# A change to a kernel

A Trainium2 kernel in raw Bass. Each change is traced through the code before it is run; then its result is given, and at the end why.

## The inputs

From the reference program:

~~~python
kernel_name = 'mk_xattn_ffn_d1_seqx_r4_2a1544'
~~~

The reference program's inputs, by name, type and shape:

~~~text
x: float32 [16, 100, 512]
ctx_2048: float32 [16, 361, 512]
L0_xattn_Wq: float32 [512, 512]
L0_xattn_bq: float32 [512]
L0_xattn_Wkv: float32 [512, 1024]
L0_xattn_bkv: float32 [1024]
L0_xattn_Wp: float32 [512, 512]
L0_xattn_bp: float32 [512]
L0_ffn_w13: float32 [2816, 512]
L0_ffn_w2: float32 [512, 1408]
L0_ffn_norm_w: float32 [1408]
~~~

## The kernel

This version passes the check below. Parts that the changes do not touch are left out, as marked.

~~~python
from contextlib import ExitStack
import numpy as np
# ... lines 3 to 9 stand in the diff
P = 128
TOK, C, KEYS, H, HD = 1600, 512, 5776, 16, 32
FF = 1408
NK = C // P
NF = FF // P
NT = -(-TOK // P)
LAST = TOK - (NT - 1) * P
FULL = NT - 1
NU = -(-KEYS // P)
ULAST = KEYS - (NU - 1) * P
KP = NU * P
GH = 4
NG = H // GH
GC = GH * HD
PAIRT = 2 * FULL + 1
NA = H // 2 * PAIRT
PHASE = GH // 2 * PAIRT
PARTS = 3
# ... lines 28 to 33 stand in the diff
CW = [min(CHUNK, KEYS - c) for c in range(0, KEYS, CHUNK)]
NC_ = len(CW)
ODD_HEAD_AT, EVEN_HEAD_AT = [1, 3, 5, 6, 8], [13, 14, 16, 18, 20]
OUT_AT = 11
# ... lines 38 to 44 stand in the diff
DEEP = 4
W2_SPLIT = [(0, 4), (4, 8), (8, NF)]
RING = 4
MAGIC = 12582912.0
LN255 = float(np.log(255.0))
EPS = 1e-5
F16_UNIT = float(2.0 ** 24)
# ... lines 52 to 58 left out
STEP_OF_UNIT = plan_units()
# ... lines 60 to 67 left out
class Chain:
    def __init__(self, eng, sem):
        self.eng, self.sem, self.n = eng, sem, 0
    def mark(self, ins):
        self.n += 1
        ins.then_inc(self.sem, 1)
    def sync(self):
        self.eng.wait_ge(self.sem, self.n)
    def link(self, ins):
        self.mark(ins)
        self.sync()
def build(nc, x, ctxt, ctxl, Wq, bq, Wkv, bkv, Wp, bp, w13T, w2T, norm_w, eye, Qd, Kd, Vd, Od, out):
    ctx = ExitStack()
    with ctx:
        def sb(name, shape, dt):
            return ctx.enter_context(nc.sbuf_tensor(name, shape, dt))
# ... lines 84 to 107 stand in the diff
            return scope.enter_context(nc.sbuf_tensor(name, [P] + shape, dt))[:]
# ... lines 109 to 118 stand in the diff
        for r in (1, 0, 2):
            KT[r] = tmp(f"KT{r}", [KEYS], BF16)
        QT = ring("QT", 3, [NT * P], BF16)
        with ExitStack() as early:
            WQ = tmp("WQ", [NK, C], F32, early)
            XT = ring("XT", 2, [C], F32, early)
            XN = ring("XN", 2, [C], F32, early)
            XNT = ring("XNT", 2, [NK, P], F32, early)
            QF = tmp("QF", [H, HD], F32, early)
            QG = tmp("QG", [H, HD], F32, early)
            QS = ring("QS", 2, [H, P], BF16, early)
            BQ = tmp("BQ", [C], F32, early)
        S = ring("S", 2, [KP], F32)
# ... lines 132 to 138 stand in the diff
        stage.close()
        stage = ExitStack()
        ctx.enter_context(stage)
        WP = tmp("WP", [NK, C], F32, stage)
# ... lines 143 to 146 left out
        W13 = tmp("W13", [NK, WPARTS, 2 * FF], F32R, stage)
        W2 = tmp("W2", [NF, WPARTS, C], F32R, stage)
        XIF = tmp("XIF", [NK, P], F32R, stage)
# ... lines 150 to 156 stand in the diff
        Y = tmp("Y", [C], F32, stage)
        XI = ring("XI", 2, [C], BF16, stage)
        XIT = tmp("XIT", [NK, P], BF16, stage)
        TG = tmp("TG", [FF], F32, stage)
        G = tmp("G", [FF], F32, stage)
        IQ = tmp("IQ", [FF], BF16, stage)
        IQT = tmp("IQT", [NF, P], BF16, stage)
        YO = ring("YO", 2, [C], F32, stage)
# ... lines 165 to 172 stand in the diff
        M = {n: sem(n) for n in names}
        s_ct = [sem(f"s_ct{r}") for r in range(RING)]
        s_kt = [sem(f"s_kt{r}") for r in range(3)]
        s_qt = [sem(f"s_qt{r}") for r in range(3)]
        s_tr = [sem(f"s_tr{r}") for r in range(2)]
        s_vq = [sem(f"s_vq{r}") for r in range(3)]
        block = ctx.enter_context(nc.Block())
        x_v = x
        wkv_v = Wkv.rearrange("(k p) c -> p k c", p=P)
        def unit_rows(u):
            return ULAST if u == NU - 1 else P
        def unit_bank(g, u):
            if g == 0 or STEP_OF_UNIT[g, u] < 0:
                return (PO if u % 2 else PK)[:, 0:2 * GC]
            half = g * NU + u - first_of_step(g, u)
            return PK[:, half * 2 * GC:(half + 1) * 2 * GC]
# ... lines 189 to 193 left out
        def last_of_step(g, u):
            a, b = UNITS[STEP_OF_UNIT[g, u]][-1]
            return a * NU + b
        def stored_v(kb):
            return (kb - NBT) // 2 + 1
# ... lines 199 to 207 stand in the diff
                k = g * NU + u
                n = unit_rows(u)
                if k >= RING:
                    sp.wait_ge(M["s_ku"], k - RING + 1)
# ... lines 212 to 224 stand in the diff
                    sp.dma_start(Kd[g, KEYS - ULAST:KEYS], KS[0:ULAST, full]).then_inc(M["s_kl"], 16)
# ... lines 226 to 245 stand in the diff
                    sp.wait_ge(M["s_xn"], t - 1)
                if t < FULL:
# ... lines 248 to 252 left out
            def load_head(h, piece):
# ... lines 254 to 264 left out
                sp.dma_start_transpose(KT[h % 3][:, c0:c0 + w].rearrange("p (a n) -> p a n", a=1),
                                       Kd[h // GH, c0:c0 + w, h % GH, :]).then_inc(s_kt[h % 3], 16)
            load_x(0)
            load_wg(0)
            for u in range(RING):
                load_unit(0, u)
            sp.dma_start(ident[:, :], eye).then_inc(M["s_w"], 16)
# ... lines 272 to 277 stand in the diff
                if t + 3 < NT:
                    load_x(t + 3)
                while nxt < min(NU, NB * t + 10):
                    load_unit(0, nxt)
                    nxt += 1
                if t == NT - 1:
                    load_wg(1)
                    for u in UNITS[-1]:
# ... lines 286 to 295 stand in the diff
                sp.dma_start(Od[:, 2 * HD * p:2 * HD * (p + 1)].rearrange("(t p) c -> p t c", p=P),
                             AO[p % 2]).then_inc(M[f"s_ao{p % 2}"], 16)
            def load_w13(k, e):
                cols = slice(e * 2 * FF // WSP, (e + 1) * 2 * FF // WSP)
                sp.dma_start(W13F[:, k, cols], w13T[k * P:(k + 1) * P, cols]).then_inc(M[f"f_w{k % 2}"], 16)
# ... lines 301 to 306 stand in the diff
            for i in range(NA):
                p, j = divmod(i, PAIRT)
                for g, u in UNITS.get(i + 3, []):
                    if u == 0:
                        load_wg(g)
# ... lines 312 to 321 stand in the diff
                    k = i - WP_AT
                    sp.dma_start(WP[:, k, :], Wp[k * P:(k + 1) * P, :]).then_inc(M["f_c"], 16)
                if i == WP_AT:
                    sp.dma_start(BP, bp.partition_broadcast(P)).then_inc(M["f_c"], 16)
# ... lines 326 to 329 left out
                    load_head(2 * p + 1, ODD_HEAD_AT.index(j))
                if j in EVEN_HEAD_AT and p + 1 < H // 2:
                    load_head(2 * p + 2, EVEN_HEAD_AT.index(j))
# ... lines 333 to 341 stand in the diff
                    load_w13(k, e)
            sp.wait_ge(M["s_pv"], NA)
# ... lines 344 to 388 left out
        def _(pe):
            def unit(g, u, slices=range(NK)):
                k = g * NU + u
                n = unit_rows(u)
                if 0 in slices:
                    pe.wait_ge(s_ct[k % RING], 16 * (k // RING + 1))
                    if u == 0:
                        pe.wait_ge(M["s_wg"], 16 * (g + 1))
                        pe.wait_ge(M["s_wg1"], 16 * (g + 1))
# ... lines 398 to 408 stand in the diff
            def x_transpose(t):
                pe.wait_ge(M["s_xn"], t + 1)
                if t:
                    pe.wait_ge(M["s_tpe"], t)
                for c in range(NK):
                    last = pe.transpose(PS[0][:, c * P:(c + 1) * P], XN[t % 2][:, c * P:(c + 1) * P], ident[:, :])
                last.then_inc(M["s_tp"], 1)
            x_transpose(0)
            for t in range(NT):
# ... lines 418 to 420 left out
                for c in range(NK):
                    last = pe.matmul(PS[1][:, 0:C], XNT[t % 2][:, c, :], WQ[:, c, :],
# ... lines 423 to 430 left out
            def scores(i, c):
# ... lines 432 to 439 left out
                for f in range(0, CW[c], 512):
                    w = min(512, CW[c] - f)
                    for h, q0, r, p0 in segs:
                        last = pe.matmul(PS[n % 2][p0:p0 + r, f:f + w], QT[h % 3][0:PARTS * HD, q0:q0 + r],
                                         KT[h % 3][0:PARTS * HD, c * CHUNK + f:c * CHUNK + f + w],
                                         start=True, stop=True)
                last.then_inc(M["s_qk"], 1)
            def values(i, part):
                _, segs = tile_of(i)
                g = i // PHASE
                h = segs[0][0] % GH
                w = HD * len(segs)
# ... lines 452 to 460 stand in the diff
                                     VI[g % 2][:, u, h * HD:h * HD + w], start=(u == 0), stop=(u == NU - 1))
                last.then_inc(M["s_pv"] if part == NPV - 1 else M["s_pvp"], 1)
# ... lines 463 to 472 left out
            def transposes(t):
# ... lines 474 to 478 left out
                for c in range(NK):
                    last = pe.transpose(PO[:, c * P:c * P + n], OL[t % 2][0:n, c * P:(c + 1) * P], ident[0:n, 0:n])
                last.then_inc(M["f_tp"], 1)
            def expand(t, half):
# ... lines 483 to 487 left out
                for f in range(0, FF, 512):
                    w = min(512, FF - f)
                    for c in range(NK):
                        if t == 0 and half == 0 and f == 0:
                            pe.wait_ge(M["f_lo"], c + 1)
                        for a in range(WPARTS):
                            last = pe.matmul(PS[half][0:n, f:f + w], XIF[:, c, 0:n],
# ... lines 495 to 501 stand in the diff
                if s < NT:
# ... lines 503 to 508 left out
                    for c in range(NK):
                        last = pe.matmul(PK[0:n, :], OT[:, c, 0:n], WP[:, c, :], start=(c == 0), stop=(c == NK - 1))
# ... lines 511 to 515 left out
                if 0 <= s - 3:
# ... lines 517 to 524 left out
                    for k in range(NF):
                        for a in range(WPARTS):
                            last = pe.matmul(PK[0:n, :], IQF[:, k, 0:n], W2[:, k, a, :],
# ... lines 528 to 534 left out
        def _(act):
            def unit_out(g, u):
                k = g * NU + u
                n = unit_rows(u)
                kb = g * NBT + u // NB
# ... lines 540 to 556 stand in the diff
                act.activation(sd[:, t % 2, 0:1], mv[:, t % 2, 1:2], ACT.Sqrt).then_inc(M["s_act"], 1)
            def x_transposed(t):
                act.wait_ge(M["s_tp"], t + 1)
                if t >= 2:
                    act.wait_ge(M["s_q"], t - 1)
# ... lines 562 to 567 left out
            for t in range(NT):
                if t + 2 < NT:
                    x_sqrt(t + 2)
                if t + 1 < NT:
# ... lines 572 to 577 stand in the diff
                j = i % PAIRT
                act.wait_ge(M["s_pv"], i + 1)
# ... lines 580 to 590 left out
            for i in range(NA + LAG - 1):
                if i < NA:
                    act.wait_ge(M["s_mx"], i + 1)
# ... lines 594 to 603 stand in the diff
                if n < NK:
                    act.wait_ge(M[f"f_w{n % 2}"], 16 * WSP * (n // 2 + 1))
                    w, f = W13[:, n:n + 1], W13F[:, n:n + 1]
                else:
                    act.wait_ge(M["f_w2"], 16)
                    lo, hi = W2_SPLIT[n - NK]
# ... lines 610 to 643 left out
        @block.vector
# ... lines 645 to 694 stand in the diff
                j = t % 2
                v.wait_ge(M[f"s_x{j}"], 16 * (t // 2 + 1) + (16 if t == FULL else 0))
                link(v.bn_stats(st[:, j, 0:6], XT[j]))
                link(v.bn_aggr(mv[:, j, :], st[:, j, 0:6]))
                v.tensor_scalar(mv[:, j, 1:2], mv[:, j, 1:2], EPS, None, ALU.add).then_inc(M["s_sd"], 1)
# ... lines 700 to 703 left out
                v.tensor_scalar(XN[j], XT[j], mv[:, j, 0:1], sd[:, j, 1:2], ALU.subtract, ALU.mult).then_inc(M["s_xn"], 1)
# ... lines 705 to 709 left out
            for t in range(NT):
# ... lines 711 to 715 left out
                v.wait_ge(M["s_q"], t + 1)
                qf = QF.rearrange("p h d -> p (h d)")
                v.tensor_tensor(qf, PS[1][:, 0:C], BQ, ALU.add).then_inc(M["s_qe"], 1)
                v.wait_ge(M["s_qe"], t + 1)
# ... lines 720 to 726 stand in the diff
                if t >= 2:
                    v.wait_ge(M[f"s_qd{j}"], 16 * (t // 2))
                v.tensor_scalar(QS[j][:, :, 0:PARTS * HD].rearrange("p h (a d) -> p h a d", a=PARTS),
                                QG.unsqueeze(2).to_broadcast([P, H, PARTS, HD]), -MAGIC, None,
                                ALU.add).then_inc(M["s_qs"], 1)
                if t == NBT - 1:
                    finish(batch(0, t))
            for m in range(2):
                sl = slice(m * LAST, (m + 1) * LAST)
# ... lines 736 to 748 stand in the diff
                v.memset(S[a][:, KEYS:KP], PAD_SCORE).then_inc(M["s_pad"], 1)
            for i in range(NA):
# ... lines 751 to 755 left out
                for c in range(NC_):
# ... lines 757 to 764 left out
                    if c == 1:
                        if i in v_step_of:
                            v_step(v_step_of[i])
                        if i % PAIRT == 4 and i > PAIRT:
                            pr = i // PAIRT - 1
# ... lines 770 to 777 stand in the diff
                if n < NK:
                    w, f = W13[:, n:n + 1], W13F[:, n:n + 1]
                else:
                    lo, hi = W2_SPLIT[n - NK]
# ... lines 782 to 857 left out
                    split_lo(NK + s)
# ... lines 859 to 938 stand in the diff
                gp.wait_ge(M["s_rz"], p + 1)
                r = RZ[:, p * PAIRT:(p + 1) * PAIRT]
                for m in range(2):
# ... lines 942 to 949 stand in the diff
                if part == 0:
                    gp.wait_ge(s_tr[i % 2], 16 * (i // 2 + 1))
                if i >= 2:
                    gp.wait_ge(*((M["s_pv"], i - 1) if part == NPV - 1 else (M["s_pvp"], (NPV - 1) * (i - 2) + part + 1)))
                gp.tensor_copy(PT[i % 2][:, 2 * t0:2 * t1, :].rearrange("p (t b) q -> p t b q", b=2),
                               PP[i % 2][:, t0:t1, :].bitcast(U8).rearrange("p t (q b) -> p t b q", b=2)).then_inc(M["s_un"], 1)
            def split_w13(k):
                w = W13[:, k]
                gp.wait_ge(M[f"f_w{k % 2}"], 16 * WSP * (k // 2 + 1))
                gp.tensor_scalar(w[:, 0, :], W13F[:, k, :], 1.0, 0.0, ALU.mult, ALU.add).then_inc(M["f_hi"], 1)
# ... lines 960 to 982 stand in the diff
            for _, work, args in sorted(todo, key=lambda w: w[0]):
                work(*args)
            normalise(H // 2 - 1)
            gp.wait_ge(M["f_c"], 16 * (NK + 1))
# ... lines 987 to 1017 left out
def kernel(x, ctx_2048, L0_xattn_Wq, L0_xattn_bq, L0_xattn_Wkv, L0_xattn_bkv, L0_xattn_Wp, L0_xattn_bp,
# ... lines 1019 to 1023 left out
    arrays = {
# ... lines 1025 to 1027 left out
        "Wq": f(L0_xattn_Wq), "bq": f(L0_xattn_bq), "Wkv": f(L0_xattn_Wkv), "bkv": f(L0_xattn_bkv),
        "Wp": f(L0_xattn_Wp), "bp": f(L0_xattn_bp),
# ... lines 1030 to 1041 stand in the diff
    build(nc, *args, *scratch, out)
    r = run_bass_kernel_spmd(nc, [arrays], core_ids=[0])
    return r.results[0]["out"].reshape(16, TOK // 16, C)
~~~

## The check

Each version is built for the chip and then run in the instruction-level simulator with its race detector on. The run must end, and the outputs must be finite and agree with the reference within bounds. A version can fail by a data race, a semaphore race, a deadlock, NaN or inf, wrong values, a read of memory that it has not written, or a refusal by the build. The simulator fills memory that was never written with NaN and refuses most reads of bytes that still belong to an earlier tile.

## Change 1, to the kernel above

~~~diff
--- before.py
+++ after.py
@@ -3,7 +3,7 @@
 import concourse.bass as bass
 from concourse import mybir
 F32, BF16, F16 = mybir.dt.float32, mybir.dt.bfloat16, mybir.dt.float16
-U8, U16, F32R = mybir.dt.uint8, mybir.dt.uint16, mybir.dt.float32r
+I8, U8, U16, F32R = mybir.dt.int8, mybir.dt.uint8, mybir.dt.uint16, mybir.dt.float32r
 ALU = mybir.AluOpType
 ACT = mybir.ActivationFunctionType
 X = mybir.AxisListType.X
@@ -28,6 +28,8 @@
 WPARTS = 2
 PV_PART = (0, 12, 24, 36, NU)
 NPV = len(PV_PART) - 1
+VT_LO = (0, 16, 32)
+K_CAST, K_SPLIT, K_STORE = 1, 2, 3
 LAG = 4
 PAD_SCORE = 1.0e30
 CHUNK = 1536
@@ -38,7 +40,6 @@
 NB = 4
 BATCH = [list(range(b, min(b + NB, NU))) for b in range(0, NU, NB)]
 NBT = len(BATCH)
-V_BY_DVE = NBT // 2
 WSP = 4
 WP_AT = (NG - 1) * PHASE + 4
 EARLY_W = {0: WP_AT + NK, 1: NA - PAIRT + 2}
@@ -84,24 +85,24 @@
         def sem(name):
             return ctx.enter_context(nc.semaphore(name))
         ident = sb("ident", [P, P], F32)
-        bkv_b = sb("bkv_b", [P, 2, 2, GC], F32)
+        e0 = sb("e0", [P, P], F32)
+        bk_b = sb("bk_b", [P, 2, GC], F32)
+        BV = sb("BV", [P, NG], F32)
+        SV = sb("SV", [P, NG], F32)
+        VMX = sb("VMX", [P, 2, NBT], F32)
+        VS3 = sb("VS3", [P, 2, 3], F32)
         SQN = sb("SQN", [P, NT, H], F32)
         SQP = sb("SQP", [P, H // 2], F32)
-        SVB = sb("SVB", [P, C], F32)
         ZB = sb("ZB", [P, NA], F32)
         RZ = sb("RZ", [P, NA], F32)
-        VM = sb("VM", [P, GC], F32)
-        VT = sb("VT", [P, GC], F32)
-        VA = sb("VA", [P, GC], F32)
-        VR = sb("VR", [P, GC], F32)
         MN = sb("MN", [P, 2, NC_], F32)
-        MS = sb("MS", [P, 2, NC_], F32)
-        L255 = sb("L255", [P, NC_], F32)
+        MS = sb("MS", [P, 2, 1], F32)
+        MJ = sb("MJ", [P, NC_], F32)
         st = sb("st", [P, 2, 8], F32)
         mv = sb("mv", [P, 2, 2], F32)
         sd = sb("sd", [P, 2, 2], F32)
         am = sb("am", [P, 3, H], F32)
-        kam = sb("kam", [P, 3, NB * GH], F32)
+        kam = sb("kam", [P, 2, 2, NB * GH], F32)
         sc = sb("sc", [P, DEEP, 16], F32)
         stage = ExitStack()
         def tmp(name, shape, dt, scope=stage):
@@ -109,10 +110,14 @@
         def ring(name, n, shape, dt, scope=stage):
             return [tmp(f"{name}{r}", shape, dt, scope) for r in range(n)]
         CT = ring("CT", RING, [NK, P], F32)
-        KVB = ring("KVB", 2, [2, NB, GC], F32)
+        KB = ring("KB", 2, [NB, GH, HD + 1], F32)
+        VS = ring("VS", 2, [NB * P], F32)
+        KI = tmp("KI", [NB, GC], I8)
         KD = tmp("KD", [NB, GC], F32)
+        KE = tmp("KE", [NB, GC], F32)
         KS = tmp("KS", [NB, GH, P], BF16)
-        VQ = ring("VQ", 3, [NB, GC], F32)
+        VQ = ring("VQ", 3, [NB * P], F32)
+        VB = ring("VB", 2, [NB * P], BF16)
         WG = tmp("WG", [NK, 2, GC], F32)
         VI = [tmp("VI0", [NU, GC], BF16)]
         KT = [None] * 3
@@ -132,7 +137,7 @@
         Pr = ring("Pr", 2, [NU // 2, P, 2], U8)
         PP = ring("PP", 2, [NU // 2, P], U16)
         with ExitStack() as early:
-            VF = tmp("VF", [NU, GC], F32, early)
+            VF = tmp("VF", [KP], F32, early)
         PT = ring("PT", 2, [NU, P], U16)
         VI.append(tmp("VI1", [NU, GC], BF16))
         AO = ring("AO", 2, [NT, 2 * HD], F32)
@@ -150,7 +155,7 @@
         IQF = tmp("IQF", [NF, P], F32R, stage)
         WN = tmp("WN", [FF], F32, stage)
         OL = ring("OL", 2, [C], F32, stage)
-        OL2 = SVB[:]
+        OL2 = tmp("OL2", [C], F32, stage)
         OT = tmp("OT", [NK, P], F32, stage)
         XB = tmp("XB", [C], F32, stage)
         X1 = ring("X1", DEEP, [C], F32, stage)
@@ -165,8 +170,8 @@
         PS = [ctx.enter_context(nc.psum_tensor(f"PS{i}", [P, CHUNK], F32)) for i in range(2)]
         PO = ctx.enter_context(nc.psum_tensor("PO", [P, C], F32))
         PK = ctx.enter_context(nc.psum_tensor("PK", [P, C], F32))
-        names = """cst s_x0 s_x1 s_w s_sd s_xn s_tp s_tpe s_q s_qe s_qs s_qd0 s_qd1 s_wg s_wg1 s_bk0 s_bk1 s_ku s_kve s_kb
-                   s_kr s_kq s_kd s_kl s_kp s_vd0 s_vd1 s_vmf s_var s_vr s_vi s_vi0 s_qk s_ev s_mx s_exp s_pad s_pvp s_pv s_pve s_rz
+        names = """cst s_x0 s_x1 s_w s_sd s_xn s_tp s_tpe s_q s_qe s_qs s_qd0 s_qd1 s_wg s_wg1 s_bk0 s_bk1 s_bv s_ku s_kve
+                   s_kr s_kn s_ki s_kc s_k6 s_k8 s_kh s_kd s_kl s_kp s_vd0 s_vd1 s_vr s_vt s_vg s_vi s_wp s_qk s_ev s_mx s_exp s_pad s_pvp s_pv s_pve s_rz
                    s_nrm s_un s_ao0 s_ao1 s_dve s_act s_pool
                    f_ol0 f_ol1 f_ol2 f_ola f_tp f_tpe f_pr f_x1 f_xb f_xba f_sd1 f_sd1d f_xi f_xit
                    f_up0 f_up f_rl f_g f_ss f_sd2 f_sd2d f_gw f_iq f_iqt f_dn f_yo f_out0 f_out1 f_w0 f_w1 f_w2 f_hi f_lo f_c f_wn f_fsc f_xif f_iqf""".split()
@@ -199,9 +204,12 @@
         dve_batches = {}
         for g in range(1, NG):
             for b, us in enumerate(BATCH):
-                dve_batches.setdefault(STEP_OF_UNIT[g, us[-1]] + 3, []).append((g, b))
+                dve_batches.setdefault(STEP_OF_UNIT[g, us[-1]] + 2, []).append((g, b))
         v_step_of = {STEP_OF_UNIT[g, NU - 1] + 4: g for g in range(1, NG)}
-        v_loads = {STEP_OF_UNIT[g, NU - 1] + 4 + b: (g, b) for g in range(1, NG) for b in range(NBT)}
+        v_loads = {}
+        for g in range(1, NG):
+            for b in range(NBT):
+                v_loads.setdefault(STEP_OF_UNIT[g, NU - 1] + 4 + b // 2, []).append((g, b))
         @block.sync
         def _(sp):
             def load_unit(g, u):
@@ -212,13 +220,14 @@
                 sp.dma_start(CT[k % RING][:, :, 0:n], ctxl if u == NU - 1 else ctxt[u]).then_inc(s_ct[k % RING], 16)
             def store_v(g, b):
                 kb, us = g * NBT + b, BATCH[b]
-                sp.wait_ge(M["s_kb"], kb + 1)
-                sp.dma_start(Vd[(g - 1) * NU + us[0]:(g - 1) * NU + us[-1] + 1].rearrange("u p c -> p u c"),
-                             KVB[kb % 2][:, 1, 0:len(us), :]).then_inc(M[f"s_vd{kb % 2}"], 16)
+                sp.wait_ge(M["s_kve"], g * NU + us[-1] + 1)
+                sp.dma_start(Vd[g - 1, :, us[0] * P:(us[-1] + 1) * P],
+                             VS[kb % 2][:, 0:len(us) * P]).then_inc(M[f"s_vd{kb % 2}"], 16)
             def store_k(g, b):
                 kb, us = g * NBT + b, BATCH[b]
                 full = len(us) - (us[-1] == NU - 1)
                 sp.wait_ge(M["s_kp"], kb + 1)
+                sp.wait_ge(M["s_kh"], kb + 1)
                 sp.dma_start(Kd[g, us[0] * P:(us[0] + full) * P].rearrange("(n p) h c -> p n (h c)", p=P),
                              KS[:, 0:full].rearrange("p n h c -> p n (h c)")).then_inc(M["s_kd"], 16)
                 if full < len(us):
@@ -226,20 +235,23 @@
             def load_wg(g):
                 if g:
                     sp.wait_ge(M["s_ku"], g * NU)
-                if g >= 2:
-                    sp.wait_ge(M["s_kb"], NBT * (g - 1))
-                for w in range(2):
-                    sp.dma_start(bkv_b[:, g % 2, w, :], bkv[w * C + g * GC:w * C + (g + 1) * GC]
-                                 .partition_broadcast(P)).then_inc(M[f"s_bk{g % 2}"], 16)
+                sp.dma_start(bk_b[:, g % 2, :], bkv[g * GC:(g + 1) * GC].partition_broadcast(P)).then_inc(M[f"s_bk{g % 2}"], 16)
                 sp.dma_start(WG[:, :, 0, :], wkv_v[:, :, g * GC:(g + 1) * GC]).then_inc(M["s_wg"], 16)
                 sp.dma_start(WG[:, :, 1, :], wkv_v[:, :, C + g * GC:C + (g + 1) * GC]).then_inc(M["s_wg1"], 16)
             def load_v(g, b):
                 kb, us = g * NBT + b, BATCH[b]
                 sp.wait_ge(M[f"s_vd{kb % 2}"], 16 * stored_v(kb))
                 if kb >= NBT + 3:
-                    sp.wait_ge(M["s_vi"], kb - 2 - V_BY_DVE)
-                sp.dma_start(VQ[kb % 3][:, 0:len(us), :],
-                             Vd[(g - 1) * NU + us[0]:(g - 1) * NU + us[-1] + 1].rearrange("u p c -> p u c")).then_inc(s_vq[kb % 3], 16)
+                    sp.wait_ge(M["s_vg"], kb - NBT - 2)
+                sp.dma_start(VQ[kb % 3][:, 0:len(us) * P],
+                             Vd[g - 1, :, us[0] * P:(us[-1] + 1) * P]).then_inc(s_vq[kb % 3], 16)
+            def turn_v(g, b):
+                kb, us = g * NBT + b, BATCH[b]
+                sp.wait_ge(M["s_vg"], kb - NBT + 1)
+                if b == 0 and g >= 2:
+                    sp.wait_ge(M["s_pv"], PHASE * (g - 1))
+                sp.dma_start_transpose(VI[g % 2][:, us[0]:us[-1] + 1, :],
+                                       VB[kb % 2][:, 0:len(us) * P]).then_inc(M["s_vi"], 16)
             def load_x(t):
                 s = M[f"s_x{t % 2}"]
                 if t >= 2:
@@ -272,6 +284,8 @@
             load_x(1)
             sp.dma_start(WQ, Wq.rearrange("(k p) c -> p k c", p=P)).then_inc(M["s_w"], 16)
             sp.dma_start(BQ, bq.partition_broadcast(P)).then_inc(M["s_w"], 16)
+            for g in range(NG):
+                sp.dma_start(BV[:, g:g + 1], bkv[C + g * GC:C + (g + 1) * GC].rearrange("(p a) -> p a", a=1)).then_inc(M["s_bv"], 16)
             load_x(2)
             nxt = RING
             for t in range(NT):
@@ -286,10 +300,12 @@
                         load_unit(*u)
                     for piece in range(1, NC_):
                         load_head(0, piece)
-                if 1 <= t <= NBT:
-                    store_k(0, t - 1)
+                if 3 <= t:
+                    store_k(0, t - 3)
                 sp.wait_ge(M["s_qs"], t + 1)
                 sp.dma_start(Qd[t * P:(t + 1) * P], QS[t % 2]).then_inc(M[f"s_qd{t % 2}"], 16)
+            for b in range(NT - 3, NBT):
+                store_k(0, b)
             load_head(0, NC_)
             def store_out(p):
                 sp.wait_ge(M["s_nrm"], p + 1)
@@ -301,6 +317,11 @@
             sp.wait_ge(M["s_qd0"], 16 * (-(-NT // 2)))
             sp.wait_ge(M["s_qd1"], 16 * (NT // 2))
             load_head(0, 0)
+            for n, lo in enumerate(VT_LO):
+                sp.wait_ge(M["s_vt"], n + 1)
+                hi = VT_LO[n + 1] if n + 1 < len(VT_LO) else NU
+                sp.dma_start_transpose(VI[0][:, lo:hi, :],
+                                       VI[1][:, lo:hi, :].rearrange("p u c -> p (u c)")).then_inc(M["s_vi"], 16)
             for s in range(3):
                 for g, u in UNITS[s]:
                     load_unit(g, u)
@@ -312,10 +333,10 @@
                     load_unit(g, u)
                 for g, b in dve_batches.get(i, []):
                     store_v(g, b)
-                for g, b in dve_batches.get(i - 2, []):
+                for g, b in dve_batches.get(i - K_STORE, []):
                     store_k(g, b)
-                if i in v_loads:
-                    load_v(*v_loads[i])
+                for g, b in v_loads.get(i, []):
+                    load_v(g, b)
                 if j == OUT_AT and p:
                     store_out(p - 1)
                 if 0 <= i - WP_AT < NK:
@@ -333,9 +354,9 @@
                 sp.wait_ge(M["s_exp"], i + 1)
                 if i >= 2:
                     sp.wait_ge(M["s_un"], NPV * (i - 1))
-                else:
-                    sp.wait_ge(*((M["s_vi"], NBT - V_BY_DVE) if i else (M["s_vi0"], V_BY_DVE)))
                 sp.dma_start_transpose(PP[i % 2], Pr[i % 2].rearrange("p t q b -> p (t q b)").bitcast(U16)).then_inc(s_tr[i % 2], 16)
+                for g, b in v_loads.get(i - 1, []):
+                    turn_v(g, b)
             sp.wait_ge(M["s_qk"], NC_ * NA)
             for k in range(len(EARLY_W), NK):
                 for e in range(WSP):
@@ -398,11 +419,21 @@
                     done = first_of_step(g, u) if g and STEP_OF_UNIT[g, u] >= 0 else k - 1
                     if done > 0:
                         pe.wait_ge(M["s_kve"], done)
+                bank = unit_bank(g, u)
                 for c in slices:
-                    last = pe.matmul(unit_bank(g, u)[0:n, 0:2 * GC], CT[k % RING][:, c, 0:n], WG[:, c, :, :],
-                                     start=(c == 0), stop=(c == NK - 1))
+                    for d in range(2 * (c % 2), 2 * (c % 2) + 2):
+                        if c < 2:
+                            pe.matmul(bank[0:n, 0:GC], CT[k % RING][:, d, 0:n], WG[:, d, 0, :], start=(d == 0), stop=False)
+                        else:
+                            last = pe.matmul(bank[:, GC:GC + n], WG[:, d, 1, :], CT[k % RING][:, d, 0:n],
+                                             start=(d == 0), stop=(d == NK - 1))
+                    if c == 1:
+                        if u == 0:
+                            pe.wait_ge(M[f"s_bk{g % 2}"], 16 * (g // 2 + 1))
+                        pe.matmul(bank[0:n, 0:GC], e0[:, 0:n], bk_b[:, g % 2, :], start=False, stop=True)
                 if NK - 1 in slices:
                     last.then_inc(M["s_ku"], 1)
+            pe.wait_ge(M["cst"], 1)
             for u in BATCH[0]:
                 unit(0, u)
             pe.wait_ge(M["s_w"], 16 * 3)
@@ -452,9 +483,7 @@
                 pe.wait_ge(M["s_un"], NPV * i + part + 1)
                 if part == 0:
                     if i % PHASE == 0:
-                        pe.wait_ge(M["s_vi"], NBT * (g + 1) - V_BY_DVE)
-                        if g == 0:
-                            pe.wait_ge(M["s_vi0"], V_BY_DVE)
+                        pe.wait_ge(M["s_vi"], 16 * (len(VT_LO) + NBT * g))
                     pe.wait_ge(*((M["s_pve"], i) if i else (M["s_kve"], NU + NB)))
                 for u in range(*PV_PART[part:part + 2]):
                     last = pe.matmul(PO[:, 0:w], PT[i % 2][:, u, :].bitcast(F16),
@@ -495,7 +524,7 @@
                                              W13[:, c, a, half * FF + f:half * FF + f + w],
                                              start=(c == 0 and a == 0), stop=(c == NK - 1 and a == WPARTS - 1))
                 last.then_inc(M["f_up" if half else "f_up0"], 1)
-            pe.wait_ge(M["f_c"], 16 * (NK + 1))
+            pe.wait_ge(M["s_wp"], NK)
             pe.wait_ge(M["s_ev"], NC_ * NA)
             transposes(0)
             for s in range(NT + 3):
@@ -540,17 +569,35 @@
                 act.wait_ge(M["s_ku"], last_of_step(g, u) + 1 if g and STEP_OF_UNIT[g, u] >= 0 else k + 1)
                 if u % NB == 0:
                     if kb >= 2:
-                        act.wait_ge(M["s_kq"], kb - 1)
+                        act.wait_ge(M["s_kr"], kb - 1)
                     if kb >= NBT + 2:
                         act.wait_ge(M[f"s_vd{kb % 2}"], 16 * stored_v(kb - 2))
-                if u == NU - 1:
-                    act.wait_ge(M["s_vmf"], 2 * g + 1)
-                if g == 0:
-                    act.activation(KVB[kb % 2][0:n, 0, u % NB, :], unit_bank(g, u)[0:n, 0:GC], ACT.Copy)
-                    act.activation(VF[0:n, u, :], unit_bank(g, u)[0:n, GC:2 * GC], ACT.Copy).then_inc(M["s_kve"], 1)
-                    return
-                act.activation(KVB[kb % 2][0:n, :, u % NB, :], unit_bank(g, u)[0:n, 0:2 * GC].rearrange("p (a c) -> p a c", a=2),
-                               ACT.Copy).then_inc(M["s_kve"], 1)
+                if k == 0:
+                    act.wait_ge(M["s_bv"], 16 * NG)
+                bank = unit_bank(g, u)
+                act.activation(KB[kb % 2][0:n, u % NB, :, 0:HD], bank[0:n, 0:GC].rearrange("p (h d) -> p h d", d=HD), ACT.Copy)
+                v_to = VS[kb % 2][:, u % NB * P:u % NB * P + n] if g else VF[:, u * P:u * P + n]
+                act.activation(v_to, bank[:, GC:GC + n], ACT.Identity, bias=BV[:, g:g + 1]).then_inc(M["s_kve"], 1)
+            def k_round(g, b):
+                kb, n = g * NBT + b, len(BATCH[b])
+                act.wait_ge(M["s_kn"], kb + 1)
+                act.activation(KI[:, 0:n, :].rearrange("p n (h d) -> p n h d", d=HD), KB[kb % 2][:, 0:n, :, 0:HD],
+                               ACT.Copy, scale=127.0).then_inc(M["s_ki"], 1)
+                act.wait_ge(M["s_ki"], kb + 1)
+                if kb:
+                    act.wait_ge(M["s_kp"], kb)
+                act.activation(KE[:, 0:n, :], KI[:, 0:n, :], ACT.Copy).then_inc(M["s_kc"], 1)
+            def k_high(g, b):
+                kb, n = g * NBT + b, len(BATCH[b])
+                if kb:
+                    act.wait_ge(M["s_kd"], 16 * kb)
+                if b == 0 and g:
+                    act.wait_ge(M["s_kl"], 16 * g)
+                for a, (full, done) in enumerate(((KD, "s_k6"), (KE, "s_k8"))):
+                    act.wait_ge(M[done], kb + 1)
+                    top = full[:, 0:n, :].bitcast(BF16).rearrange("p n (h d w) -> p n h d w", d=HD, w=2)[:, :, :, :, 1]
+                    last = act.activation(KS[:, 0:n, :, a * HD:(a + 1) * HD], top, ACT.Copy)
+                last.then_inc(M["s_kh"], 1)
             act.wait_ge(M["cst"], 1)
             def x_sqrt(t):
                 act.wait_ge(M["s_sd"], t + 1)
@@ -572,6 +619,10 @@
                     x_transposed(t + 1)
                 for u in (BATCH[t + 1] if t + 1 < NBT else []):
                     unit_out(0, u)
+                if 1 <= t <= NBT:
+                    k_high(0, t - 1)
+                if t < NBT:
+                    k_round(0, t)
             act.wait_ge(M["s_pad"], 2)
             def values_out(i):
                 p, segs = tile_of(i)
@@ -594,10 +645,14 @@
                     if i >= 2:
                         act.wait_ge(s_tr[i % 2], 16 * (i // 2))
                     act.activation(Pr[i % 2].rearrange("p t q b -> p t b q"),
-                                   S[i % 2].rearrange("p (t b q) -> p t b q", b=2, q=P), ACT.Exp, bias=MS[:, i % 2, NC_ - 1:NC_],
+                                   S[i % 2].rearrange("p (t b q) -> p t b q", b=2, q=P), ACT.Exp, bias=MS[:, i % 2, 0:1],
                                    scale=-1.0, accum_out=ZB[:, i:i + 1]).then_inc(M["s_exp"], 1)
                 for u in UNITS.get(i + 1, []):
                     unit_out(*u)
+                for g, b in dve_batches.get(i - K_CAST, []):
+                    k_round(g, b)
+                for g, b in dve_batches.get(i - K_SPLIT, []):
+                    k_high(g, b)
                 if i >= LAG - 1:
                     values_out(i - LAG + 1)
             def split_hi(n):
@@ -645,50 +700,43 @@
         def _(v):
             chain = Chain(v, M["s_dve"])
             link = chain.link
-            v.memset(L255[:, 0:NC_ - 1], 0.0)
-            v.memset(L255[:, NC_ - 1:NC_], LN255)
+            v.memset(e0[:, :], 0.0).then_inc(chain.sem, 1)
+            chain.n += 1
+            chain.sync()
+            v.memset(e0[0:1, :], 1.0)
             for a in range(2):
                 link(v.memset(AO[a], 0.0))
                 link(v.memset(QS[a], 0.0))
-                link(v.memset(KVB[a], 0.0))
-            link(v.memset(VF[:, NU - 1, :], 0.0))
+                link(v.memset(KB[a], 127.0e-8))
+                link(v.memset(VS[a], 0.0))
+            link(v.memset(VF[:, (NU - 1) * P:KP], 0.0))
             v.memset(KS, 0.0).then_inc(M["cst"], 1)
             v.wait_ge(M["cst"], 1)
             def batch(g, b):
                 kb = g * NBT + b
-                n = len(BATCH[b])
                 us = BATCH[b]
-                B_ = KVB[kb % 2]
-                vals = VF[:, us[0]:us[-1] + 1, :] if g == 0 else B_[:, 1, 0:n, :]
-                v.wait_ge(M["s_kb"], kb + 1)
-                if b == 0 and g:
-                    v.wait_ge(M["s_var"], g)
-                chain.mark(v.tensor_reduce((VM if b == 0 else VT)[:, :], vals.rearrange("p n c -> p c n"), X, ALU.max,
-                                           apply_absolute_value=True))
-                if kb >= 1:
-                    v.wait_ge(M["s_kq"], kb)
-                chain.mark(v.tensor_reduce(kam[:, 0, 0:n * GH], B_[:, 0, 0:n, :].rearrange("p n (h d) -> p n h d", d=HD),
+                n = len(us)
+                w = (n - 1) * P + unit_rows(us[-1])
+                K_ = kam[:, kb % 2]
+                v.wait_ge(M["s_kve"], g * NU + us[-1] + 1)
+                if kb >= 2:
+                    v.wait_ge(M["s_k6"], kb - 1)
+                chain.mark(v.tensor_reduce(K_[:, 0, 0:n * GH], KB[kb % 2][:, 0:n].rearrange("p n h d -> p (n h) d"),
                                            X, ALU.max, apply_absolute_value=True))
                 yield
-                chain.sync()
-                if b:
-                    ins = v.tensor_tensor(VM[:, :], VM[:, :], VT[:, :], ALU.max)
-                    ins.then_inc(M["s_vmf"], 1) if b == NBT - 1 else chain.mark(ins)
-                chain.mark(v.tensor_scalar(kam[:, 1, 0:n * GH], kam[:, 0, 0:n * GH], 1.0 / 127.0, 1e-8, ALU.mult, ALU.max))
+                vals = VS[kb % 2][:, 0:w] if g else VF[:, us[0] * P:us[0] * P + w]
+                chain.mark(v.tensor_reduce(VMX[:, g % 2, b:b + 1], vals, X, ALU.max, apply_absolute_value=True))
                 yield
                 chain.sync()
-                if b == NBT - 1:
-                    v.wait_ge(M["s_vmf"], 2 * g + 2)
-                v.reciprocal(kam[:, 2, 0:n * GH], kam[:, 1, 0:n * GH]).then_inc(M["s_kr"], 1)
+                v.reciprocal(K_[:, 1, 0:n * GH], K_[:, 0, 0:n * GH]).then_inc(M["s_kr"], 1)
                 yield
                 v.wait_ge(M["s_kr"], kb + 1)
             def v_step(g):
-                v.wait_ge(M["s_var"], g + 1)
-                link(v.tensor_scalar(VT[:, :], VA[:, :], 1.0 / 127.0, 1e-8, ALU.mult, ALU.max))
-                v.tensor_scalar(SVB[:, g * GC:(g + 1) * GC], VT[:, :], F16_UNIT, None, ALU.mult)
-                if g:
-                    v.wait_ge(M["s_vi"], NBT * g - V_BY_DVE)
-                v.reciprocal(VR[:, :], VT[:, :]).then_inc(M["s_vr"], 1)
+                T = VS3[:, g % 2]
+                link(v.tensor_reduce(T[:, 0:1], VMX[:, g % 2, :], X, ALU.max))
+                link(v.tensor_scalar(T[:, 1:2], T[:, 0:1], 1.0 / 127.0, 1e-8, ALU.mult, ALU.max))
+                link(v.tensor_scalar(SV[:, g:g + 1], T[:, 1:2], F16_UNIT, None, ALU.mult))
+                v.reciprocal(T[:, 2:3], T[:, 1:2]).then_inc(M["s_vr"], 1)
                 v.wait_ge(M["s_vr"], g + 1)
             v.wait_ge(M["s_w"], 16 * 3)
             def layernorm(t):
@@ -720,7 +768,7 @@
                 link(v.tensor_scalar(qf, qf, float(1.0 / np.sqrt(np.float32(HD))), None, ALU.mult))
                 link(v.tensor_reduce(am[:, 0, :], QF, X, ALU.max, apply_absolute_value=True))
                 link(v.tensor_scalar(am[:, 1, :], am[:, 0, :], 1.0 / 127.0, 1e-8, ALU.mult, ALU.max))
-                v.tensor_scalar(SQN[:, t, :], am[:, 1, :], -1.0, None, ALU.mult)
+                v.tensor_scalar(SQN[:, t, :], am[:, 1, :], -1.0 / 127.0, None, ALU.mult)
                 link(v.reciprocal(am[:, 2, :], am[:, 1, :]))
                 link(v.tensor_tensor(QG, QF, am[:, 2, :].unsqueeze(2).to_broadcast([P, H, HD]), ALU.mult))
                 link(v.tensor_scalar(QG, QG, MAGIC, None, ALU.add))
@@ -736,13 +784,11 @@
                 last = v.tensor_copy(SQP[sl, :], SQN[sl, FULL, :].rearrange("p (a b) -> p a b", b=2)[:, :, m])
                 link(last)
             v_step(0)
-            for b in range(V_BY_DVE):
-                us = BATCH[b]
-                q = VF[:, us[0]:us[-1] + 1, :]
-                link(v.tensor_tensor(q, q, VR[:, :].unsqueeze(1).to_broadcast([P, len(us), GC]), ALU.mult))
-                link(v.tensor_scalar(q, q, MAGIC, None, ALU.add))
-                v.tensor_scalar(VI[0][:, us[0]:us[-1] + 1, :], q, -MAGIC, None, ALU.add).then_inc(M["s_vi0"], 1)
-            v.wait_ge(M["s_vi0"], V_BY_DVE)
+            for n, lo in enumerate(VT_LO):
+                hi = VT_LO[n + 1] if n + 1 < len(VT_LO) else NU
+                q = VF[:, lo * P:hi * P]
+                link(v.tensor_scalar(q, q, VS3[:, 0, 2:3], MAGIC, ALU.mult, ALU.add))
+                v.tensor_scalar(VI[1][:, lo:hi, :].rearrange("p u c -> p (u c)"), q, -MAGIC, None, ALU.add).then_inc(M["s_vt"], 1)
             v.wait_ge(M["s_qd0"], 16 * (-(-NT // 2)))
             v.wait_ge(M["s_qd1"], 16 * (NT // 2))
             for a in range(2):
@@ -770,8 +816,8 @@
                             v.reciprocal(RZ[:, pr * PAIRT:(pr + 1) * PAIRT],
                                          ZB[:, pr * PAIRT:(pr + 1) * PAIRT]).then_inc(M["s_rz"], 1)
                 v.wait_ge(M["s_ev"], NC_ * (i + 1))
-                v.tensor_tensor_scan(MS[:, i % 2, :], MN[:, i % 2, :], L255[:, :], 3.0e38, ALU.min,
-                                     ALU.add).then_inc(M["s_mx"], 1)
+                v.tensor_scalar(MJ[:, :], MN[:, i % 2, :], LN255, None, ALU.add, ALU.min,
+                                accum_out=MS[:, i % 2, 0:1]).then_inc(M["s_mx"], 1)
             v.wait_ge(M["s_exp"], NA)
             v.reciprocal(RZ[:, NA - PAIRT:NA], ZB[:, NA - PAIRT:NA]).then_inc(M["s_rz"], 1)
             def split_lo(n):
@@ -859,80 +905,48 @@
         @block.gpsimd
         def _(gp):
             link = Chain(gp, M["s_pool"]).link
-            absmax = bass.bass_isa.ReduceOp.absmax
-            def bias(g, b):
-                kb = g * NBT + b
-                n = len(BATCH[b])
-                us = BATCH[b]
-                B_ = KVB[kb % 2]
-                if us[-1] == NU - 1:
-                    gp.wait_ge(M["s_kr"], kb - 1)
-                    if g:
-                        gp.wait_ge(M[f"s_vd{kb % 2}"], 16 * stored_v(kb - 2))
-                    gp.memset(B_[:, :, len(us) - 1, :], 0.0).then_inc(M["s_vmf"], 1)
-                    gp.wait_ge(M["s_vmf"], 2 * g + 1)
-                gp.wait_ge(M["s_kve"], g * NU + us[-1] + 1)
-                if b == 0:
-                    gp.wait_ge(M[f"s_bk{g % 2}"], 32 * (g // 2 + 1))
-                parts = [(slice(0, P), 0, n)]
-                if us[-1] == NU - 1:
-                    parts = [(slice(0, P), 0, n - 1), (slice(0, ULAST), n - 1, n)]
-                for m, (r, lo, hi) in enumerate(parts):
-                    rr = r.stop
-                    for w in range(2):
-                        kv = VF[r, us[0] + lo:us[0] + hi, :] if w and g == 0 else B_[r, w, lo:hi, :]
-                        ins = gp.tensor_tensor(kv, kv,
-                                               bkv_b[r, g % 2, w, :].unsqueeze(1)
-                                               .to_broadcast([rr, hi - lo, GC]), ALU.add)
-                        if m == len(parts) - 1 and w == 1:
-                            ins.then_inc(M["s_kb"], 1)
-                        else:
-                            link(ins)
-                gp.wait_ge(M["s_kb"], kb + 1)
+            def k_scale(g, b):
+                kb, n = g * NBT + b, len(BATCH[b])
+                m = n * GH
+                gp.wait_ge(M["s_kr"], kb + 1)
+                KA = KB[kb % 2][:, 0:n].rearrange("p n h d -> p (n h) d")[:, :, 0:HD]
+                gp.tensor_tensor(KA, KA, kam[:, kb % 2, 1, 0:m].unsqueeze(2).to_broadcast([P, m, HD]),
+                                 ALU.mult).then_inc(M["s_kn"], 1)
             def k_parts(g, b):
-                kb = g * NBT + b
-                n = len(BATCH[b])
-                B_ = KVB[kb % 2]
-                gp.wait_ge(M["s_kr"], kb + 1)
+                kb, n = g * NBT + b, len(BATCH[b])
                 m = n * GH
                 v3 = lambda a: a[:, 0:n, :].rearrange("p n (h d) -> p (n h) d", d=HD)
-                v2 = lambda a: a[:, 0:n, :].rearrange("p n c -> p (n c)")
-                part = lambda a: KS[:, 0:n, :, a * HD:(a + 1) * HD].rearrange("p n h d -> p (n h) d")
-                KA = B_[:, 0]
-                link(gp.tensor_tensor(v3(KA), v3(KA), kam[:, 2, 0:m].unsqueeze(2).to_broadcast([P, m, HD]), ALU.mult))
-                link(gp.tensor_scalar(v2(KA), v2(KA), 1.0, MAGIC, ALU.mult, ALU.add))
-                link(gp.tensor_scalar(v2(KA), v2(KA), 1.0, -MAGIC, ALU.mult, ALU.add))
-                gp.tensor_tensor(v3(KD), v3(KA), kam[:, 1, 0:m].unsqueeze(2).to_broadcast([P, m, HD]),
-                                 ALU.mult).then_inc(M["s_kq"], 1)
-                gp.wait_ge(M["s_kq"], kb + 1)
+                top = lambda a: a[:, 0:n, :].bitcast(BF16).rearrange("p n (h d w) -> p (n h) d w", d=HD, w=2)[:, :, :, 1]
+                gp.wait_ge(M["s_kc"], kb + 1)
+                if kb:
+                    gp.wait_ge(M["s_kh"], kb)
+                gp.tensor_tensor(v3(KD), v3(KE), kam[:, kb % 2, 0, 0:m].unsqueeze(2).to_broadcast([P, m, HD]),
+                                 ALU.mult).then_inc(M["s_k6"], 1)
+                gp.wait_ge(M["s_k6"], kb + 1)
+                gp.tensor_tensor(v3(KE), v3(KD), top(KD), ALU.subtract).then_inc(M["s_k8"], 1)
+                gp.wait_ge(M["s_k8"], kb + 1)
                 if kb:
                     gp.wait_ge(M["s_kd"], 16 * kb)
                 if b == 0 and g:
                     gp.wait_ge(M["s_kl"], 16 * g)
-                link(gp.tensor_scalar(part(0), v3(KD), 1.0, 0.0, ALU.mult, ALU.add))
-                link(gp.tensor_tensor(v3(KD), v3(KD), part(0), ALU.subtract))
-                link(gp.tensor_scalar(part(1), v3(KD), 1.0, 0.0, ALU.mult, ALU.add))
-                gp.tensor_tensor(part(2), v3(KD), part(1), ALU.subtract).then_inc(M["s_kp"], 1)
-                gp.wait_ge(M["s_kp"], kb + 1)
-            def v_max(g):
-                gp.wait_ge(M["s_vmf"], 2 * g + 2)
-                gp.partition_all_reduce(VA[:, :], VM[:, :], P, absmax).then_inc(M["s_var"], 1)
+                gp.tensor_tensor(KS[:, 0:n, :, 2 * HD:3 * HD].rearrange("p n h d -> p (n h) d"), v3(KE), top(KE),
+                                 ALU.subtract).then_inc(M["s_kp"], 1)
             def v_quant(g, b):
+                k = g * NBT + b
                 us = BATCH[b]
-                k = g * NBT + b
-                n = len(us)
-                q = VQ[k % 3][:, 0:n, :] if g else VF[:, us[0]:us[-1] + 1, :]
-                if b == 0 or g == 0:
+                w = (len(us) - 1) * P + unit_rows(us[-1])
+                q = VQ[k % 3][:, 0:w]
+                if b == 0:
                     gp.wait_ge(M["s_vr"], g + 1)
-                    if g >= 2:
-                        gp.wait_ge(M["s_pv"], PHASE * (g - 1))
-                if g:
-                    gp.wait_ge(s_vq[k % 3], 16 * ((k - NBT) // 3 + 1))
-                link(gp.tensor_tensor(q, q, VR[:, :].unsqueeze(1).to_broadcast([P, n, GC]), ALU.mult))
-                link(gp.tensor_scalar(q, q, 1.0, MAGIC, ALU.mult, ALU.add))
-                gp.tensor_scalar(VI[g % 2][:, us[0]:us[-1] + 1, :], q, 1.0, -MAGIC, ALU.mult,
-                                 ALU.add).then_inc(M["s_vi"], 1)
-                gp.wait_ge(M["s_vi"], k + 1 - V_BY_DVE)
+                gp.wait_ge(s_vq[k % 3], 16 * ((k - NBT) // 3 + 1))
+                link(gp.tensor_scalar(q, q, VS3[:, g % 2, 2:3], MAGIC, ALU.mult, ALU.add))
+                if k >= NBT + 2:
+                    gp.wait_ge(M["s_vi"], 16 * (len(VT_LO) + k - NBT - 1))
+                gp.tensor_scalar(VB[k % 2][:, 0:w], q, 1.0, -MAGIC, ALU.mult, ALU.add).then_inc(M["s_vg"], 1)
+            def scale_wp(k):
+                gp.wait_ge(M["f_c"], 16 * (NK + 1))
+                gp.wait_ge(M["s_vr"], NG)
+                gp.tensor_scalar(WP[:, k, :], WP[:, k, :], SV[:, k:k + 1], 1.0, ALU.mult, ALU.mult).then_inc(M["s_wp"], 1)
             def normalise(p):
                 a = AO[p % 2]
                 gp.wait_ge(M["s_pve"], PAIRT * (p + 1))
@@ -942,8 +956,7 @@
                     w = a[:, 0:FULL, m * HD:(m + 1) * HD]
                     link(gp.tensor_tensor(w, w, r[:, m * FULL:(m + 1) * FULL].unsqueeze(2).to_broadcast([P, FULL, HD]), ALU.mult))
                 w = a[:, FULL, :]
-                link(gp.tensor_tensor(w, w, r[:, 2 * FULL:2 * FULL + 1].to_broadcast([P, 2 * HD]), ALU.mult))
-                gp.tensor_tensor(a, a, SVB[:, 2 * HD * p:2 * HD * (p + 1)].unsqueeze(1).to_broadcast([P, NT, 2 * HD]),
+                gp.tensor_tensor(w, w, r[:, 2 * FULL:2 * FULL + 1].to_broadcast([P, 2 * HD]),
                                  ALU.mult).then_inc(M["s_nrm"], 1)
             def unpack(i, part):
                 t0, t1 = PV_PART[part] // 2, PV_PART[part + 1] // 2
@@ -960,23 +973,21 @@
                 gp.wait_ge(M["f_hi"], k + 1)
                 gp.tensor_tensor(w[:, 1, :], W13F[:, k, :], w[:, 0, :].bitcast(F32), ALU.subtract).then_inc(M["f_lo"], 1)
             gp.wait_ge(M["cst"], 1)
-            gp.wait_ge(M["s_w"], 16 * 3)
-            bias(0, 0)
-            for b in range(NBT):
-                if b + 1 < NBT:
-                    bias(0, b + 1)
-                elif b == NBT - 1:
-                    v_max(0)
-                k_parts(0, b)
-            for b in range(V_BY_DVE, NBT):
-                v_quant(0, b)
+            for b in range(NBT + 1):
+                if b < NBT:
+                    k_scale(0, b)
+                if b:
+                    k_parts(0, b - 1)
+            gp.memset(VB[0], 0.0).then_inc(M["s_pool"], 1)
+            gp.memset(VB[1], 0.0).then_inc(M["s_pool"], 1)
             todo = []
             for g in range(1, NG):
                 end = STEP_OF_UNIT[g, NU - 1]
                 for b, us in enumerate(BATCH):
-                    todo += [(STEP_OF_UNIT[g, us[-1]] + 1, bias, (g, b)), (STEP_OF_UNIT[g, us[-1]] + 3.5, k_parts, (g, b)),
-                             (end + 5 + b, v_quant, (g, b))]
-                todo.append((end + 3, v_max, (g,)))
+                    step = STEP_OF_UNIT[g, us[-1]] + 2
+                    todo += [(step + 1, k_scale, (g, b)), (step + 2, k_parts, (g, b)),
+                             (end + 4.8 + b // 2, v_quant, (g, b))]
+            todo += [(WP_AT + 6 + k, scale_wp, (k,)) for k in range(NK)]
             todo += [(i + 2.3 + 0.2 * part, unpack, (i, part)) for i in range(NA) for part in range(NPV)]
             todo += [(PAIRT * (p + 1) + LAG + 1, normalise, (p,)) for p in range(H // 2 - 1)]
             todo += [(step + WSP + 1, split_w13, (k,)) for k, step in EARLY_W.items()]
@@ -1030,12 +1041,12 @@
         "w13T": f(f(L0_ffn_w13).T), "w2T": f(f(L0_ffn_w2).T), "norm_w": f(L0_ffn_norm_w),
         "eye": np.eye(P, dtype=np.float32),
     }
-    nc = bacc.Bacc("TRN2", target_bir_lowering=False, num_devices=1)
+    nc = bacc.Bacc("TRN2", target_bir_lowering=False, num_devices=1, dynamic_dma_scratch_size=2048)
     args = [nc.dram_tensor(n, arrays[n].shape, F32, kind="ExternalInput").ap() for n in _INS]
     scratch = [
         nc.dram_tensor("q_rows", (NT * P, H, P), BF16, kind="Internal").ap(),
         nc.dram_tensor("k_rows", (NG, KEYS, GH, P), BF16, kind="Internal").ap(),
-        nc.dram_tensor("v_rows", ((NG - 1) * NU, P, GC), F32, kind="Internal").ap(),
+        nc.dram_tensor("v_rows", (NG - 1, P, KP), F32, kind="Internal").ap(),
         nc.dram_tensor("attn_out", (NT * P, C), F32, kind="Internal").ap(),
     ]
     out = nc.dram_tensor("out", (TOK, C), F32, kind="ExternalOutput").ap()
~~~

### Trace

1. The hunks in order.
 - `I8` is added. `VT_LO` and `K_CAST, K_SPLIT, K_STORE = 1, 2, 3` come in; `V_BY_DVE` goes.
 - Small buffers: `e0`, `bk_b`, `BV`, `SV`, `VMX`, `VS3`, `MJ` replace `bkv_b`, `SVB`, `VM/VT/VA/VR`, `L255`; `MS` and `kam` are reshaped.
 - Rings: `KVB` becomes `KB` (33 columns per head) and `VS`; `KI`, `KE`, `VB` are new; `VQ` and `VF` hold V with channels on partitions; `OL2` gets its own tile.
 - Semaphores: `s_bv s_kn s_ki s_kc s_k6 s_k8 s_kh s_vt s_vg s_wp` arrive; `s_kb s_kq s_vmf s_var s_vi0` go.
 - SP: `dve_batches` moves to +2, `v_loads` holds two batches per step, `turn_v` is added, the `s_vi` wait ahead of the P transposes goes, and `store_k` is later.
 - PE: K with a bias matmul, V transposed, both in one bank. ACT: `k_round`, `k_high`. DVE: smaller batches, V quantised into `VI[1]`. Pool: `k_scale`, `k_parts`, `v_quant`, `scale_wp`, new sort keys. Scratch is 2048 and `v_rows` is reshaped.

2. Constants. NU = 46, ULAST = 16, NBT = 12, NT = 13, PAIRT = 25, PHASE = 50, NA = 200, NPV = 4, NC_ = 4.

3. PE unit. c = 0, 1 runs K with d = 0..3, then `e0[:, 0:n]` times `bk_b` with `stop=True`; c = 2, 3 runs V with d = 0..3. Does V's `start` at d = 0 damage K? K's group is complete by then, and the Trainium skill's PSUM page says that the flag clears bits, not data. `e0` is written before `cst`, and PE has `pe.wait_ge(M["cst"], 1)`. `bk_b` is awaited at 16, 16, 32, 32 for g = 0..3 on alternating semaphores, and one DMA per group supplies that. Closed.

4. K arithmetic. The memset column 127e-8 sets the floor, so amax/127 has floor 1e-8 as before. `KE*amax` is 127 times too large, and `-1.0 / 127.0` in `SQN` removes that. KS parts are top(KD), top(KE) and KE − top(KE), and the three sum to KD. Closed, apart from the int8 cast rounding, which is not printed.

5. Prologue order. Can ACT stall at `k_high(0, t-1)`? It needs `s_k6` and `s_k8` from `k_parts(0, t-1)`, and it waits itself for `s_kd` at 16(t−1), the store of batch t−2 at SP trip t+1. That needs `s_qs` = t+1, whose transposed x came from ACT trip t−1. At t = 12, `load_head(0, 1..3)` reads 3·1536 = 4608 keys, batches 0..8, and batch 8 was stored at t = 11. The wait inside `load_head` is left out. Stores 10 and 11 follow the loop. No cycle is visible.

6. VF aliasing. VF is 5888·4 = 23552 bytes; PT0 and PT1 are 11776 each, 23552 together, so VI1 starts after VF. DVE writing VI1 from VF does not overlap. SP waits for `s_vt` 1, 2, 3 before the P transposes that let `unpack` write PT. Closed.

7. KB reuse. `unit_out` now waits for `s_kr` ≥ kb−1, which covers only DVE's read of batch kb−2. Pool's `k_scale` and ACT's `k_round` also use that slot. If batch kb−2 ends at step s, `k_round` runs at ACT trip s+3, after that trip's `unit_out`. The first unit of kb, at step s', is evicted at trip s'−1. With one unit per step s' = s+5 and order holds; with two in some step s' can be s+4 or less and the slot is overwritten early. `plan_units` is left out, so this is only possible.

8. V path for g = 1, with E = STEP_OF_UNIT[1, 45].
 - SP `load_v` trips: `STEP_OF_UNIT[g, NU - 1] + 4 + b // 2`, so b = 0, 1 at E+4 and b = 2, 3 at E+5.
 - SP `turn_v` comes from `v_loads.get(i - 1, [])`, so b = 0, 1 at trip E+5, after that trip's P transpose.
 - Pool: `(end + 4.8 + b // 2, v_quant, (g, b))`, so b = 0, 1 at E+4.8 and b = 2, 3 at E+5.8.
 - Pool: `i + 2.3 + 0.2 * part` for `unpack`.

9. Do b = 0, 1 get through? Their loads are issued at SP trip E+4 before its waits, `s_vr` comes from DVE's `v_step` at trip E+4, and k = 12, 13 skip the `s_vi` wait. They sort ahead of `unpack(E+2, 3)` at E+4.9. SP trip E+4 needs that unpack, but Pool at this point needs nothing later from SP. Closed.

10. Does b = 2 get through? k = 14, and `if k >= NBT + 2` is true. It waits for `s_vi` ≥ 16·(3 + 14 − 12 − 1) = 64. The three startup transposes give 48, and the only other increment is in `turn_v`. So Pool at key E+5.8 waits for `turn_v(1, 0)`.

11. When does SP issue `turn_v(1, 0)`? At trip i = E+5, behind `sp.wait_ge(M["s_un"], NPV * (i - 1))`, that is `s_un` ≥ 4(E+4). Only `unpack` increments `s_un`, once per part. Items 0..E+3 with all four parts make 4(E+4), so the last one needed is `unpack(E+3, 3)`.

12. Where is `unpack(E+3, 3)` in Pool's list? Its key is E+3+2.3+0.6 = E+5.9. `v_quant(1, 2)` has E+5.8, which is smaller. `sorted(todo, key=lambda w: w[0])` therefore puts `v_quant(1, 2)` first. Parts 0, 1, 2 at 5.3, 5.5 and 5.7 precede it; part 3 follows.

13. Could something break the cycle? Pool's stream is in program order and stays at its semaphore wait. SP waits for `s_un` at 4(E+4) while it stands at 4(E+4) − 1, so `turn_v(1, 0)` is not issued. `s_vi` stays at 48. No other engine increments either name. Dropping the fixed E, the arithmetic holds for every placement of units. The cycle closes: Pool waits for SP, SP waits for Pool.

14. A further place: `turn_v` for b = 0 and 1 share `s_vi` in one trip with no wait for the first to land, while Pool waits for the first alone. The DMA page warns that two DMAs in flight on one semaphore can fill each other's count. This wait would be ambiguous, but the block in step 13 holds before either is issued.

15. Remaining places. `scale_wp` waits for `f_c` 80 and `s_vr` 4, and PE then waits for `s_wp` 4. `MJ` is scratch on one engine. `VB` is zeroed before use; stale padded keys are quantised values of an earlier batch and so stay finite, and the pad score gives them zero weight. The space total cannot be formed from the printed lines.

16. Weighing. The SP and Pool cycle at trip E+5 of group 1 is certain on every schedule. The KB overwrite could come earlier but depends on a hidden plan; the shared `s_vi` comes later. The forecast is a hang: Pool stuck on `s_vi` ≥ 64 and SP on `s_un` ≥ 4(E+4).

Verdict before the run: it deadlocks (chance of passing: 5 in 100).

### Result

The version failed with a data race.

~~~text
RaceCondition: Single-core race (core 0)
WRITE(KB1) without proper synchronization with prior op WRITE(KB1) which is Pool instruction #76, but this WRITE is only synchronized with Pool instructions through #75.
Prior Instruction I-25247 :  PL TensorTensor wait:S[s_kr]>=14 out=[dt.float32@KB1_set:[[528, 128], [33, 16], [1, 32]]] in=[dt.float32@KB1_set:[[528, 128], [33, 16], [1, 32]], dt.float32@kam_set+48:[[64, 128], [1, 16], [0, 32]]] op=AluOpType.mult  update:S[s_kn]++1
Current Instruction I-19468 : ACT Activation wait:S[s_vd1]>=16 out=[dt.float32@KB1_set:[[528, 128], [33, 4], [1, 32]]] in=[dt.float32@PK_set:[[512, 128], [1, 128]], 0, 1, 0] func=ActivationFunctionType.Copy 
~~~

## Trying a fix

Step 7 found it. Pool #76, waiting for `s_kr` >= 14, is `k_scale(1, 1)`; the ACT write with `s_vd1` >= 16 into `KB1` opens batch 15, ahead of `k_round(1, 1)`. Moving `k_high` and `k_round` ahead of `unit_out` keeps the buffer count.

~~~diff
--- before.py
+++ after.py
@@ -648,10 +648,10 @@
                                    S[i % 2].rearrange("p (t b q) -> p t b q", b=2, q=P), ACT.Exp, bias=MS[:, i % 2, 0:1],
                                    scale=-1.0, accum_out=ZB[:, i:i + 1]).then_inc(M["s_exp"], 1)
+                for g, b in dve_batches.get(i - K_SPLIT, []):
+                    k_high(g, b)
+                for g, b in dve_batches.get(i - K_CAST, []):
+                    k_round(g, b)
                 for u in UNITS.get(i + 1, []):
                     unit_out(*u)
-                for g, b in dve_batches.get(i - K_CAST, []):
-                    k_round(g, b)
-                for g, b in dve_batches.get(i - K_SPLIT, []):
-                    k_high(g, b)
                 if i >= LAG - 1:
                     values_out(i - LAG + 1)
@@ -942,5 +942,5 @@
                 link(gp.tensor_scalar(q, q, VS3[:, g % 2, 2:3], MAGIC, ALU.mult, ALU.add))
                 if k >= NBT + 2:
-                    gp.wait_ge(M["s_vi"], 16 * (len(VT_LO) + k - NBT - 1))
+                    gp.wait_ge(M["s_vi"], 16 * (len(VT_LO) + (k - NBT) // 2 * 2))
                 gp.tensor_scalar(VB[k % 2][:, 0:w], q, 1.0, -MAGIC, ALU.mult, ALU.add).then_inc(M["s_vg"], 1)
             def scale_wp(k):
@@ -979,6 +979,6 @@
                 if b:
                     k_parts(0, b - 1)
-            gp.memset(VB[0], 0.0).then_inc(M["s_pool"], 1)
-            gp.memset(VB[1], 0.0).then_inc(M["s_pool"], 1)
+            link(gp.memset(VB[0], 0.0))
+            link(gp.memset(VB[1], 0.0))
             todo = []
             for g in range(1, NG):
@@ -987,5 +987,5 @@
                     step = STEP_OF_UNIT[g, us[-1]] + 2
                     todo += [(step + 1, k_scale, (g, b)), (step + 2, k_parts, (g, b)),
-                             (end + 4.8 + b // 2, v_quant, (g, b))]
+                             (end + 4.95 + b // 2, v_quant, (g, b))]
             todo += [(WP_AT + 6 + k, scale_wp, (k,)) for k in range(NK)]
             todo += [(i + 2.3 + 0.2 * part, unpack, (i, part)) for i in range(NA) for part in range(NPV)]
~~~

`k_round` at trip s+3 now precedes an eviction at that trip; a plan reaching trip s+2 would still race. Three hidden faults are mended: key 4.95 puts `v_quant(1, 2)` after `unpack(E+3, 3)`, breaking step 13's cycle; `s_vi` >= 80 counts both transposes of step 14; `link` counts the two `VB` memsets, whose uncounted increments let Pool's chain waits pass early. Space is unchanged. The left-out plan and the unseen int8 rounding are the main risks. Chance of passing: 72 in 100.

The patched version passed the check.

The run confirms that this race is gone and no other check fails; the patched version was not run on a chip. The patch cures the fault through the waits of `k_round`, which ACT now passes before the eviction; evictions give up their place ahead of `k_high` and `k_round`. `unit_out` still has no wait of its own for `k_round`, so the order rests on the left-out plan. No run tested the `s_vi`, `link` and 4.95 hunks alone, so the three hidden faults rest on reading the code and not on a run.

## Why change 1 failed

The deciding rule, that engines are ordered only by semaphores, is on the Trainium skill's architecture page. DVE's increment of `s_kr` says nothing of the later accesses by Pool and ACT. Before the change `unit_out` waited for `s_kq`, incremented by Pool's last read of the slot. A chip is harmed: by ACT's own stream order the new unit replaces K of batch 13 before `k_round` reads it.

The trace in hindsight. Step 7 left the fault undecided: "`plan_units` is left out, so this is only possible". Step 16 ranked it below the hang for that reason. The printed `unit_bank` was not weighed. `PK[:, half * 2 * GC:(half + 1) * 2 * GC]` with 2·GC = 256 gives two halves of 512 columns, and `last_of_step` takes `UNITS[...][-1]`: steps holding two units are planned for. Within a group, from a batch's last unit to the first unit two batches on is five units (step 7's s+5 does not hold from batch 10 to the next group's batch 0, only three units on, unless the plan leaves idle steps), so one doubled step among them, with no idle step, gives s' = s+4 and the overwrite.

Order mattered too. The race comes at group 1's batch 3, while the hang of steps 8 to 13 starts only after unit 45. Recounted, that hang holds (5.8 sorts before 5.9, `s_vi` stays at 48), but no run reached it with the old key. The patched version ran to the end with key 4.95, which agrees with the count and does not prove it. Its wait for `s_vi` covers both transposes of a pair, so the ambiguous count of step 14 was never run either. Step 15 rightly says that `VB` is zeroed before use, but it missed that the two memsets raise `s_pool` without adding to the chain's count.

To carry over. When a change replaces the semaphore that frees a ring slot, check that the last access by every engine, in-place writers included, is still ordered before the reuse: by the new semaphore, by another wait or an explicit drain, or through the waits of an instruction that the reusing engine itself runs earlier, as those of `k_round` in the patch. Weigh a fault that needs two units per step by whether the code provides for such steps, and rank faults by when the loop reaches them.
